# A change to a kernel

A Trainium2 kernel in raw Bass. Each change is traced through the code before it is run; then its result is given, and at the end why.

## The inputs

From the reference program:

~~~python
kernel_name = 'mk_gnn_resnorm_d1_gnn_r8_304728'
_drawn_inputs = setup_inputs
def setup_inputs(seed: int=0):
    np.random.seed(seed)
    _w = jnp.asarray
    def _rec_inputs():
        import jax
        import jax.numpy as jnp
        _gk = jax.random.key(seed)
        x = -0.000202 + 1 * jax.random.normal(jax.random.fold_in(_gk, 1), (12500, 64), jnp.float32)
        src = jax.random.randint(jax.random.fold_in(_gk, 2), (400000,), 0, 12500, jnp.int32)
        dst = jax.random.randint(jax.random.fold_in(_gk, 3), (400000,), 0, 12500, jnp.int32)
        _o = jnp.argsort(dst, stable=True)
        src = src[_o]
        dst = dst[_o]
        edge_attr_16 = 0.000196303 + 1.00016 * jax.random.normal(jax.random.fold_in(_gk, 11), (400000, 16), jnp.float32)
        return (x, src, dst, edge_attr_16)
    x, src, dst, edge_attr_16 = _rec_inputs()
    def _L0_gnn_setup():
        import jax, jax.numpy as jnp
        import numpy as np
        N_NODES = 12500
        N_EDGES = 200000
        HIDDEN = 64
        EDGE_DIM = 16
        key = jax.random.key(seed)
        ks = jax.random.split(key, 9)
        x = jax.random.normal(ks[0], (N_NODES, HIDDEN), dtype=jnp.float32)
        edge_index = jax.random.randint(ks[1], (2, N_EDGES), 0, N_NODES, dtype=jnp.int32)
        edge_attr = jax.random.normal(ks[2], (N_EDGES, EDGE_DIM), dtype=jnp.float32)
        s1 = 1.0 / np.sqrt(HIDDEN * 2 + EDGE_DIM)
        s2 = 1.0 / np.sqrt(HIDDEN)
        s3 = 1.0 / np.sqrt(HIDDEN * 2)
        W1 = jax.random.uniform(ks[3], (HIDDEN * 2 + EDGE_DIM, HIDDEN), jnp.float32, -s1, s1)
        b1 = jax.random.uniform(ks[4], (HIDDEN,), jnp.float32, -s1, s1)
        W2 = jax.random.uniform(ks[5], (HIDDEN, HIDDEN), jnp.float32, -s2, s2)
        b2 = jax.random.uniform(ks[6], (HIDDEN,), jnp.float32, -s2, s2)
        W3 = jax.random.uniform(ks[7], (HIDDEN * 2, HIDDEN), jnp.float32, -s3, s3)
        b3 = jax.random.uniform(ks[8], (HIDDEN,), jnp.float32, -s3, s3)
        return {'x': x, 'edge_index': edge_index, 'edge_attr': edge_attr, 'W1': W1, 'b1': b1, 'W2': W2, 'b2': b2, 'W3': W3, 'b3': b3}
    _L0_gnn_all = _L0_gnn_setup()
    _L0_gnn_in = {k: v for k, v in _L0_gnn_all.items() if k in ('W1', 'b1', 'W2', 'b2', 'W3', 'b3')}
    del _L0_gnn_all
    return {'x': x, 'src': src, 'dst': dst, 'edge_attr_16': edge_attr_16, 'L0_gnn_W1': _L0_gnn_in['W1'], 'L0_gnn_b1': _L0_gnn_in['b1'], 'L0_gnn_W2': _L0_gnn_in['W2'], 'L0_gnn_b2': _L0_gnn_in['b2'], 'L0_gnn_W3': _L0_gnn_in['W3'], 'L0_gnn_b3': _L0_gnn_in['b3']}
def setup_inputs(seed=0):
    import zlib
    import numpy as np
    out = dict(_drawn_inputs(seed))
    spreads = {}
    factors = {}
    for name, (base, spread) in spreads.items():
        noise = np.random.default_rng([zlib.crc32(name.encode()), seed]).standard_normal(out[name].shape)
        drawn = base * np.exp(spread * noise) if base else spread * noise
        out[name] = jnp.asarray(drawn.astype(out[name].dtype))
    for name, factor in factors.items():
        out[name] = (out[name] * factor).astype(out[name].dtype)
    return out
~~~

## The kernel

This version passes the check below. Parts that the changes do not touch are left out, as marked.

~~~python
import concourse.bass as bass
import concourse.mybir as mybir
from contextlib import ExitStack
def gnn_layer(nc, x, src, dst, edge_attr, W1, b1, W2, b2, W3, b3, out):
    F32, I32, F32R = mybir.dt.float32, mybir.dt.int32, mybir.dt.float32r
    ALU, ACT, AX = mybir.AluOpType, mybir.ActivationFunctionType, mybir.AxisListType
    P = 128
    N, H = x.shape
    E, D = edge_attr.shape
    T = 8
    HT = T // 2
    G = P * T
    FULL = E // G
    TT = (E - FULL * G) // P
    assert 0 < TT < T and E == FULL * G + TT * P and 2 * H == P and T * D == P
    NG = FULL + 1
    WIN = P - H - D
    LASTW = N - WIN
    IOTA, KEYS = slice(WIN, 2 * WIN), slice(2 * WIN, 2 * WIN + P)
    UPD = slice(KEYS.stop, HT * P)
    OH, XS, EA = slice(0, WIN), slice(WIN, WIN + H), slice(WIN + H, P)
    NT = -(-N // P)
    NPAD = NT * P
    N0 = (NT - 1) * P
    NREM = N - N0
    EPS = 1e-5
    C = HT * P
    B = 24
    BODIES = FULL // B
    S = 12
    CH = 8
    RING = 3
    NW = 6
    LEAD = 4
    CHUNKS = FULL // CH
    assert B % S == 0 and B == CH * RING and B % NW == 0 and FULL - CHUNKS * CH < CH - 1 and FULL > BODIES * B
    LT = B * G * N // (E * P)
    LN = LT * P
    PER_GROUP = LN // B
    LOTS = BODIES - 1
    LAST_T = NT - LOTS * LT
    SETTLED = 4
    LOT_READ, LOT_SUM, LOT_SILU, LOT_MEAN, LOT_SQ, LOT_STD, LOT_NORM, LOT_STORE = 8, (9, 10), 12, 12, 13, 21, 22, 23
    LOT_LOAD = 2
    LH = LT // 2
    assert LN % B == 0 and LT % 2 == 0 and LAST_T == T and LT < T and SETTLED <= LOT_READ - 2
    QF = FULL // P
    QR = FULL - QF * P
    Q = QF + 1
    PER_BODY = 22
    PICKED = T - 1
    PARTS = 2
    ROW_SETS = 3
    HB = C // H
    ROUNDS = 2
    PICK_BANKS = 3
    PLACES = ROUNDS * HB
    SETS = -(-NT // PLACES)
    PIECES = [(r, c) for r in range(ROUNDS) for c in range(SETS) if c * PLACES + r * HB < NT]
    NP = len(PIECES)
    FIRST = 3
    ROW_MASK, PLACE_SHIFT = P - 1, (PLACES - 1).bit_length()
    PLACE_MASK = P * (PLACES - 1)
    SET_MASK = P * ((1 << (SETS - 1).bit_length()) - 1)
    assert 1 << PLACE_SHIFT == PLACES and (SET_MASK + P) * PLACES > NPAD and SETS * P <= 1024
    def spot(piece):
        return FIRST + piece * B // (PER_BODY * NP)
    def ended(n, r):
        return n * NP + max(j for j, (of, _) in enumerate(PIECES) if of == r)
    PICKS = 0
    while spot(ended(PICKS, ROUNDS - 1)) + LEAD + 1 < FULL:
        PICKS += 1
    BEGUN = [spot(n * NP) for n in range(PICKS)]
    TARGET = [spot(ended(n, ROUNDS - 1)) + LEAD + 1 for n in range(PICKS)]
    PICK_OF = {g: n for n, g in enumerate(TARGET)}
    assert len(set(BEGUN)) == len(PICK_OF) == PICKS and all(e - NP * (ROW_SETS - 1) < n * NP for n in range(PICKS)
                                                            for e in [ended(n, ROUNDS - 1)])
    KEYS_IN, ROWS_IN = ({b - back: n for n, b in enumerate(BEGUN)} for back in (2, 2))
    FIND_IN = {BEGUN[n] - 3: TARGET[n] // CH for n in range(PICKS) if n == 0 or TARGET[n - 1] // CH < TARGET[n] // CH}
    HALF_STEP = PER_BODY * NP // (2 * B)
    def read_in(n, r):
        e = ended(n, r)
        return spot(e) - (e < HALF_STEP or spot(e - HALF_STEP) < spot(e))
    READ_IN = {}
    for n in range(PICKS):
        for r in range(ROUNDS):
            READ_IN.setdefault(read_in(n, r), []).append((n, r))
    def ended_by(g, n, r):
        return spot(ended(n, r)) <= g
    def picked(g):
        return g in PICK_OF
    FETCH = range(S + 2, LEAD - 1, -1)
    ROWS = -(-P // len(FETCH))
    def fetched(g):
        return g % S == 0 and 2 * S <= g < FULL
    def fetched_tile(g):
        return T - 1 - picked(g)
    ROWS_OF = {g - S - 6: g for g in range(FULL) if fetched(g)}
    def tiles_of(g):
        return TT if g == FULL else T - picked(g) - fetched(g)
    def rows_landed(k, v):
        def upto(g):
            return sum(tiles_of(h) for h in range(g % S, g + 1, S))
        return 16 * upto(k * B + v)
    ctx = ExitStack()
    with ctx:
        def sb(name, shape, dt=F32):
            return ctx.enter_context(nc.sbuf_tensor(name, shape, dt))
        def pb(name, banks=()):
            return ctx.enter_context(nc.psum_tensor(name, [P, *banks, C], F32))
        def sem(name):
            return ctx.enter_context(nc.semaphore(name))
        node_d = nc.dram_tensor("node_terms", [NPAD, 2 * H], F32, kind="Internal").ap()
        sums = sb("sums", [P, NPAD])
        parts = sb("parts", [P, PARTS, NT, H], F32R)
        edge_in = sb("edge_in", [P, S, T, P])
        src_i = sb("src_i", [P, RING, CH, T], I32)
        dst_i = sb("dst_i", [P, RING, CH, T], I32)
        ea = sb("ea", [P, RING, CH, T * D])
        dst_g = sums[:, 0:Q * G].bitcast(I32).rearrange("p (q e) -> p q e", e=G)
        xs = sums[:, Q * G:Q * G + NT * H].rearrange("p (k f) -> p k f", f=H)
        changes = [sums[:, Q * G + NT * H + i * G:Q * G + NT * H + (i + 1) * G] for i in range(2)]
        assert (Q + 2) * G + NT * H <= NPAD
        X_AT, X_END = Q * G, Q * G + NT * H
        X_MID = (X_AT + X_END) // 2
        CHECKED = 5 + 3 * (Q + 1)
        CASTS = 12
        ident = sb("ident", [P, P])
        iota = sb("iota", [P, P])
        ones = sb("ones", [P, P])
        zero_col = sb("zero_col", [P, 1])
        w_in = sb("w_in", [P, NW, H])
        w_dst = sb("w_dst", [P, H])
        w_node = sb("w_node", [P, 2, 2, H])
        b_node = sb("b_node", [P, 2, H])
        w2_bd = sb("w2_bd", [P, P])
        w3a = sb("w3a", [P, H])
        b1_col = sb("b1_col", [P, 1])
        b2_rep = sb("b2_rep", [P, H])
        base_bc = sb("base_bc", [P, Q * P])
        row_i = sb("row_i", [1, 2, P], I32)
        base_i = sb("base_i", [1, Q * P], I32)
        no_node = sb("no_node", [P, T], I32)
        hi = sb("hi", [P, Q])
        lo = sb("lo", [P, Q])
        base_g = sb("base_g", [P, Q])
        base_diag = sb("base_diag", [P, Q, P])
        early = sb("early", [P, Q])
        outside = sb("outside", [P, 2])
        outside_all = sb("outside_all", [2, 1])
# ... lines 151 to 204 left out
        s_ea = [sem(f"ea_loaded{q}") for q in range(RING)]
        s_row_i = [sem(f"row_indices_loaded{j}") for j in range(2)]
        s_fetched = [[sem(f"rows_fetched{j}_{o}") for o in range(2)] for j in range(2)]
        s_tail = sem("tail_src_loaded")
# ... lines 209 to 254 left out
            def __init__(self, of):
                self.term, self.x = sem(f"{of}_term_loaded"), sem(f"{of}_x_loaded")
                self.read, self.summed, self.z3 = sem(f"{of}_read"), sem(f"{of}_summed"), sem(f"{of}_z3_done")
                self.upd, self.res, self.tot = sem(f"{of}_update_done"), sem(f"{of}_residual_added"), sem(f"{of}_features_summed")
                self.cen, self.sq, self.sqr = sem(f"{of}_centred"), sem(f"{of}_squared"), sem(f"{of}_squares_summed")
                self.var, self.std, self.rstd = sem(f"{of}_variance_done"), sem(f"{of}_std_done"), sem(f"{of}_rstd_done")
                self.norm, self.out = sem(f"{of}_normalised"), sem(f"{of}_stored")
# ... lines 262 to 264 left out
        ANY = 2
        SRC, DST = 0, 1
        REST = CHUNKS * CH
# ... lines 268 to 280 left out
        BANKS = [(k, min(k + HT, NT)) for k in range(0, NT, HT)]
# ... lines 282 to 284 left out
        def row(w):
            return w.rearrange("(a n) -> a n", a=1)
        def column(w):
            return w.rearrange("(n a) -> n a", a=1)
        msg_all = msg[:, :, :, :].rearrange("p c a f -> p (c a f)")
        def done(k, v):
            return k * B + (v + 1)
        def ring(v):
            return v // CH % RING, v % CH
        def fetch_of(g):
            n = g // S - 2
            return n % 2, n // 2
        def loaded(k, v):
            return k * 16 + 16 * (v // B + 1)
        @block.sync
        def _(sp):
            def load_chunk(c, q):
                sp.dma_start(src_i[:, q, :, :], src_c[c]).then_inc(s_src[q], 16)
                sp.dma_start(dst_i[:, q, :, :], dst_c[c]).then_inc(s_dst[q], 16)
                sp.dma_start(ea[:, q, :, :], ea_c[c]).then_inc(s_ea[q], 16)
            def load_rest(q):
                many = FULL - REST
                sp.dma_start(src_i[:, q, 0:many, :], src_r).then_inc(s_src[q], 16)
                sp.dma_start(dst_i[:, q, 0:many, :], dst_r).then_inc(s_dst[q], 16)
                sp.dma_start(ea[:, q, 0:many, :], ea_r).then_inc(s_ea[q], 16)
                sp.dma_start(src_i[:, q, many, 0:TT], src_t).then_inc(s_tail, 16)
                sp.dma_start(dst_i[:, q, many, 0:TT], dst_t).then_inc(s_tail_dst, 16)
                sp.dma_start(dst_i[:, q, many, TT:T], no_node[:, TT:T]).then_inc(s_tail_dst, 16)
                sp.dma_start(ea[:, q, many, 0:TT * D], ea_t).then_inc(s_tail_ea, 16)
# ... lines 314 to 331 left out
            load_chunk(2, 2)
            for n, (a, b) in enumerate(BANKS):
                sp.wait_ge(s_nodec, n + 1)
                sp.dma_start(node_v[:, a:b, :],
# ... lines 336 to 339 left out
            def load_window(g, w):
                at = sp.value_load(base_i[0:1, bass.ds(g, 1)], min_val=0, max_val=LASTW)
                sp.dma_start(w_in[OH, w, :], node_d[bass.ds(at, WIN), 0:H]).then_inc(s_win[w], 16)
            def load_lot(n, b):
                sp.wait_ge(lots.out, n * 16 + 16)
                sp.dma_start(y[:, 0:LT, :], x[bass.ds(b * LN, LN), :].rearrange("(k p) f -> p k f", p=P)).then_inc(lots.x, 16)
                sp.dma_start(term[:, 0:LT, :],
                             node_d[bass.ds(b * LN, LN), H:2 * H].rearrange("(k p) f -> p k f", p=P)).then_inc(lots.term, 16)
            def store_lot(n, b):
                sp.wait_ge(lots.norm, n + 1)
                sp.dma_start(out[bass.ds(b * LN, LN), :].rearrange("(k p) f -> p k f", p=P), y[:, 0:LT, :]).then_inc(lots.out, 16)
            def load_row_indices(g):
                j, _ = fetch_of(g)
                sp.dma_start(row_i[0:1, j, :], src_v[g:g + 1, :, fetched_tile(g)],
                             allow_slow_non_contiguous=True).then_inc(s_row_i[j], 16)
            def body(k, with_lot=True, last=False):
                for u in range(B):
                    sp.wait_ge(s_z1, done(k, u))
# ... lines 358 to 362 left out
                    if u % CH == CH - 1:
                        if not last:
                            load_chunk(k * RING + (RING + u // CH), u // CH)
                        elif u < CH:
                            load_rest(u // CH)
                    if with_lot and u == LOT_STORE:
                        store_lot(k - 1, k - 1)
            def redo(first):
                with sp.Fori(0, LOTS) as b:
                    load_lot(b + first, b)
                    store_lot(b + first, b)
                sp.wait_ge(lots.out, 16 * (first + LOTS + 1))
            for n in range(2):
                sp.wait_ge(s_noded[n], 16 * len(BANKS[n::2]))
            with sp.If(general == 0):
                for g in range(NW):
                    load_window(g, g)
                body(0, with_lot=False)
                for k in range(1, BODIES - 1):
                    body(k)
                body(BODIES - 1, last=True)
                for g in range(BODIES * B + NW, NG):
                    sp.wait_ge(s_z1, g - NW + 1)
# ... lines 386 to 390 left out
            with sp.Else():
# ... lines 392 to 396 left out
                def load_any(g):
                    sp.dma_start(src_i[:, 0, 0, :], src_v[g]).then_inc(a_load, 16)
                    sp.dma_start(dst_i[:, 0, 0, :], dst_v[g]).then_inc(a_load, 16)
                    sp.dma_start(ea[:, 0, 0, :], ea_v[g]).then_inc(a_load, 16)
                load_any(0)
                with sp.Fori(1, FULL) as g:
                    sp.wait_ge(a_added, g * NT)
                    sp.nop(nofuse=True)
                    load_any(g)
                sp.wait_ge(a_added, FULL * NT)
# ... lines 407 to 410 left out
                redo(0)
            first = LOTS * LT
            sp.dma_start(y[:, 0:LAST_T - 1, :], x[first * P:N0, :].rearrange("(k p) f -> p k f", p=P)).then_inc(final.x, 16)
            sp.dma_start(y[0:NREM, LAST_T - 1, :], x[N0:N, :]).then_inc(final.x, 16)
            sp.dma_start(term[:, :, :], node_v[:, first:NT, H:2 * H]).then_inc(final.term, 16)
            sp.wait_ge(final.norm, 1)
            sp.dma_start(out[first * P:N0, :].rearrange("(k p) f -> p k f", p=P), y[:, 0:LAST_T - 1, :]).then_inc(final.out, 16)
            sp.dma_start(out[N0:N, :], y[0:NREM, LAST_T - 1, :]).then_inc(final.out, 16)
            sp.wait_ge(final.out, 32)
        @block.gpsimd
        def _(pool):
# ... lines 422 to 425 left out
            nc.gpsimd.iota(iota[:], pattern=[[1, P]], base=0, channel_multiplier=0,
                           allow_small_or_imprecise_dtypes=True).then_inc(s_const, 1)
            nc.gpsimd.iota(early[:], pattern=[[P * PER_GROUP, Q]], base=-PER_GROUP * SETTLED, channel_multiplier=PER_GROUP,
                           allow_small_or_imprecise_dtypes=True).then_inc(s_const, 1)
            nc.gpsimd.iota(key_of[:], pattern=[[P, SETS]], base=0, channel_multiplier=1,
                           allow_small_or_imprecise_dtypes=True).then_inc(s_const, 1)
            nc.gpsimd.iota(place_of[:], pattern=[[P, PLACES]], base=0, channel_multiplier=0,
                           allow_small_or_imprecise_dtypes=True).then_inc(s_const, 1)
            def gather(indices, to_slot, tiles, arrived):
                for t in range(tiles):
                    pool.indirect_dma_start(
                        out=edge_in[:, to_slot, t, XS], out_offset=None, in_=x[:, :],
                        in_offset=bass.IndirectOffsetOnAxis(ap=indices[:, t:t + 1], axis=0),
                    ).then_inc(arrived, 16)
            def fill(k, v, tiles):
                q, column_of = ring(v)
                if column_of == 0:
                    pool.wait_ge(s_src[q], loaded(k, v))
                    pool.nop(nofuse=True)
                gather(src_i[:, q, column_of, :], v % S, tiles, s_xg[v % S])
            for g in range(S):
# ... lines 447 to 449 left out
            with pool.If(general == 0):
                def refill(k, v, tiles):
                    pool.wait_ge(s_in_T, done(k, v - S))
                    pool.nop(nofuse=True)
                    fill(k, v, tiles)
                for g in range(S, FULL):
# ... lines 456 to 459 left out
            with pool.Else():
                def gather_both(tiles):
                    gather(src_i[:, 0, 0, :], SRC, tiles, a_gath[SRC])
                    gather(dst_i[:, 0, 0, :], DST, tiles, a_gath[DST])
                with pool.Fori(0, FULL) as g:
                    pool.wait_ge(a_load, g * 48 + 48)
                    pool.nop(nofuse=True)
                    gather_both(T)
                pool.wait_ge(a_load, FULL * 48 + 48)
                gather_both(TT)
        @block.scalar
        def _(act):
# ... lines 472 to 477 left out
                loads += [(w_node[half, a, 0, :], W1[H:2 * H, :]), (w_node[half, a, 1, :], W3[0:H, :]),
                          (w3a[half, :], W3[H:2 * H, :]), (w2_bd[half, half], W2), (b1_col[half, :], column(b1))]
            loads += [(b2_rep[:, :], row(b2).to_broadcast([P, H])), (b_node[:, 1, :], row(b3).to_broadcast([P, H]))]
            assert len(loads) == n_weights
            for to, of in loads:
                act.dma_start(to, of).then_inc(s_w, 16)
            nc.scalar.activation(tables[:, :], zero_col[:, :], ACT.Silu, bias=zero_col[:, :])
            def cast(n):
                a, b = BANKS[n]
                nc.scalar.copy(parts[:, 0, a:b, :], xs[:, a:b, :]).then_inc(s_cast, 1)
            act.wait_ge(s_x, 16 * 2)
            for n in range(CASTS):
                cast(n)
            for n, (a, b) in enumerate(BANKS):
                act.wait_ge(s_xT, n + 1)
                if n >= 2:
                    act.wait_ge(s_node, n - 1)
                nc.scalar.copy(in_T[:, n % 2, 0:(b - a) * H], in_ps[:, n % 2, 0:(b - a) * H]).then_inc(s_xTc, 1)
                if n + CASTS < len(BANKS):
                    cast(n + CASTS)
                elif n == len(BANKS) - CASTS:
                    act.wait_ge(s_chk, CHECKED)
                    nc.scalar.copy(sums[:, 0:X_AT], zero_col[:, :].to_broadcast([P, X_AT]))
                elif n == len(BANKS) - CASTS + 4:
                    nc.scalar.copy(sums[:, X_END:NPAD], zero_col[:, :].to_broadcast([P, NPAD - X_END])).then_inc(s_clear, 1)
            act.wait_ge(s_split, len(BANKS))
            nc.scalar.copy(sums[:, X_AT:X_MID], zero_col[:, :].to_broadcast([P, X_MID - X_AT])).then_inc(s_clear, 1)
            def place_ea(k, v, tail=False):
                q, column_of = ring(v)
                act.wait_ge(s_ea[q], loaded(k, v))
                if tail:
                    act.wait_ge(s_tail_ea, 16)
                nc.scalar.copy(edge_in[:, v % S, :, EA],
                               ea[:, q, column_of, :].rearrange("p (t d) -> p t d", d=D)).then_inc(s_eac, 1)
            def copy_inputs(k, v):
                act.wait_ge(s_in_T, done(k, v))
                nc.scalar.copy(in_T[:, :, :], in_ps[:, :, :]).then_inc(s_in_c, 1)
            def first_silu(k, v):
                act.wait_ge(s_z1, done(k, v))
                nc.scalar.activation(h_T[:, :], z_ps[v % 2][:, :], ACT.Silu, bias=b1_col[:, :]).then_inc(s_h, 1)
            def second_silu(k, v):
                act.wait_ge(s_biased, done(k, v))
                nc.scalar.activation(z_ps[v % 2][:, :], z_ps[v % 2][:, :], ACT.Silu, bias=zero_col[:, :]).then_inc(s_msg, 1)
            act.wait_ge(s_flag, 1)
            general = act.value_load(flags_i[0:1, 0:1], min_val=0, max_val=1)
            late = act.value_load(flags_i[1:2, 0:1], min_val=0, max_val=1)
            def read_lot(n, b):
                nc.scalar.copy(lot_T[:, :], sums[:, bass.ds(b * LN, LN)]).then_inc(lots.read, 1)
            def update(of, n, m):
                act.wait_ge(of.summed, n * 2 + 2)
                nc.scalar.activation(term[:, 0:m, :], term[:, 0:m, :], ACT.Silu, bias=zero_col[:, :]).then_inc(of.upd, 1)
            def deviation(of, n, m):
                act.wait_ge(of.var, n + 1)
                nc.scalar.activation(rstd[:, 0:m], var[:, 0:m], ACT.Sqrt).then_inc(of.std, 1)
                nc.scalar.activation(tables[:, :], zero_col[:, :], ACT.Silu, bias=zero_col[:, :])
            def fetch_rows(g, part):
                j, before = fetch_of(g)
                rows = range(part * ROWS, min(part * ROWS + ROWS, P))
                if part == 0:
                    act.wait_ge(s_row_i[j], before * 16 + 16)
                    act.nop(nofuse=True)
                act.load(row_regs[0:len(rows)], row_i[0:1, j, rows.start:rows.stop])
                for reg, r in zip(row_regs, rows):
                    of = act.snap(reg, min_val=0, max_val=N - 1)
                    act.dma_start(edge_in[r:r + 1, g % S, fetched_tile(g), XS], x[bass.ds(of, 1), :]).then_inc(s_fetched[j][r % 2], 16)
            def step(g):
                k, u = g // B, g % B
                with_lot = 0 < k < BODIES
                second_silu(0, g)
                first_silu(0, g + 1)
                if g + 2 <= FULL:
                    copy_inputs(0, g + 2)
                if g + LEAD <= FULL:
                    place_ea(0, g + LEAD, tail=g + LEAD == FULL)
                for part, ahead in enumerate(FETCH):
                    if fetched(g + ahead):
                        fetch_rows(g + ahead, part)
                if with_lot and u == LOT_READ:
                    act.wait_ge(s_added, done(0, g - 2))
                    read_lot(k - 1, k - 1)
                if with_lot and u == LOT_SILU:
                    update(lots, k - 1, LT)
                if with_lot and u == LOT_STD:
                    deviation(lots, k - 1, LT)
            def redo(first):
                with act.Fori(0, LOTS) as b:
                    act.wait_ge(s_sums, 1)
                    read_lot(b + first, b)
                    update(lots, b + first, LT)
                    deviation(lots, b + first, LT)
            row_regs = [act.alloc_register(f"row{i}") for i in range(ROWS)]
            with act.If(general == 0):
                for g in range(LEAD):
                    place_ea(0, g)
                copy_inputs(0, 0)
                first_silu(0, 0)
                copy_inputs(0, 1)
                for g in range(FULL):
                    step(g)
                second_silu(0, FULL)
                with act.If(late == 1):
                    redo(LOTS)
            with act.Else():
                def any_group(g, loaded_to, tiles):
                    act.wait_ge(a_load, loaded_to)
                    nc.scalar.copy(edge_in[:, SRC, 0:tiles, EA],
                                   ea[:, 0, 0, 0:tiles * D].rearrange("p (t d) -> p t d", d=D)).then_inc(a_eac, 1)
                    act.wait_ge(a_z1, g + 1)
                    nc.scalar.activation(h_T[:, :], z1_ps[:, :], ACT.Silu, bias=b1_col[:, :]).then_inc(a_h, 1)
                    act.wait_ge(a_biased, g + 1)
                    nc.scalar.activation(msg_all, msg_all, ACT.Silu, bias=zero_col[:, :]).then_inc(a_msg, 1)
                act.wait_ge(a_clear, 1)
                with act.Fori(0, FULL) as g:
                    any_group(g, g * 48 + 48, T)
                any_group(FULL, FULL * 48 + 48, TT)
                redo(0)
            update(final, 0, LAST_T)
            deviation(final, 0, LAST_T)
        @block.vector
        def _(dve):
            steps = [0]
            def step_of(ins):
                ins.then_inc(s_chk, 1)
                steps[0] += 1
                dve.wait_ge(s_chk, steps[0])
            nc.vector.memset(dst_g[:, QF, :], N - 1)
            nc.vector.memset(xs[:, NT - 1, :], 0.0).then_inc(s_zeroed, 1)
            nc.vector.memset(w_in[OH, :, :], 0.0)
            nc.vector.memset(w_dst[:, :], 0.0)
            nc.vector.memset(w_node[:, :, :, :], 0.0)
            nc.vector.memset(b_node[:, :, :], 0.0)
            nc.vector.memset(w2_bd[:, :], 0.0)
# ... lines 610 to 626 left out
            nc.vector.tensor_sub(hi[:, :], hi[:, :], base_g[:, :])
            nc.vector.tensor_scalar(early[:, :], early[:, :], float(PER_GROUP * (FULL - SETTLED)), None, ALU.min)
            step_of(nc.vector.tensor_sub(lo[:, :], base_g[:, :], lo[:, :]))
            nc.vector.tensor_sub(early[:, :], early[:, :], base_g[:, :])
            step_of(nc.vector.scalar_tensor_tensor(out=hi[:, :], in0=hi[:, :], scalar=float(1 - WIN), in1=lo[:, :],
                                                   op0=ALU.add, op1=ALU.max))
            nc.vector.tensor_reduce(outside[:, 0:1], hi[:, :], AX.X, ALU.max)
            step_of(nc.vector.tensor_tensor(early[:, :], early[:, :], hi[:, :], ALU.max))
            def most_changes(dst_of, n, to, out_of):
                rows = dst_of.shape[1]
                changed = to[:, 0:rows * (n - 1)].rearrange("p (r t) -> p r t", t=n - 1)
                many = to[:, rows * (n - 1):rows * n]
                step_of(nc.vector.tensor_tensor(changed, dst_of[:, :, 1:n], dst_of[:, :, 0:n - 1], ALU.not_equal))
                step_of(nc.vector.tensor_reduce(many, changed, AX.X, ALU.add))
                step_of(nc.vector.tensor_reduce(out_of, many, AX.X, ALU.max))
# ... lines 642 to 645 left out
            step_of(nc.vector.scalar_tensor_tensor(out=outside[:, 0:1], in0=ends_all[:, :], scalar=-1.0, in1=outside[:, 0:1],
                                                   op0=ALU.add, op1=ALU.max))
            step_of(nc.vector.tensor_reduce(outside[:, 1:2], early[:, :], AX.X, ALU.max))
            dve.wait_ge(s_out_T, 1)
            step_of(nc.vector.tensor_reduce(outside_all[:, :], z2_ps[0:2, 0:P], AX.X, ALU.max))
# ... lines 651 to 655 left out
            dve.wait_ge(s_w, 16 * n_weights)
            for n, (a, b) in enumerate(BANKS):
                first, second = (parts[:, i, a:b, :] for i in range(PARTS))
                dve.wait_ge(s_cast, n + 1)
                nc.vector.tensor_sub(second, xs[:, a:b, :], first).then_inc(s_split, 1)
                dve.wait_ge(s_node, n + 1)
                if n >= 2:
                    dve.wait_ge(s_noded[n % 2], 16 * (n // 2))
                nc.vector.tensor_add(staged[n % 2][:, 0:(b - a) * P].rearrange("p (k c) -> p k c", c=P),
                                     pick_ps[n % 2][:, 0:(b - a) * P].rearrange("p (k c) -> p k c", c=P),
                                     b_node[:, :, :].rearrange("p a f -> p (a f)").unsqueeze(1).to_broadcast([P, b - a, P])
                                     ).then_inc(s_nodec, 1)
            dve.wait_ge(s_split, len(BANKS))
            nc.vector.memset(sums[:, X_MID:X_END], 0.0).then_inc(s_clear, 1)
            def window_start(g):
                return dve.value_load(base_i[0:1, bass.ds(g, 1)], min_val=0, max_val=LASTW)
            def prepare(k, v, tail=False):
                q, column_of = ring(v)
                c = v // CH
                if column_of == 0:
                    n = FULL - REST + 1 if v == REST else CH
                    dve.wait_ge(s_dst[q], loaded(k, v))
                    if v == REST:
                        dve.wait_ge(s_tail_dst, 16 * 2)
                    nc.vector.tensor_tensor(dst_rel[:, c % 2, 0:n, :], dst_i[:, q, 0:n, :],
                                            base_bc[:, v:v + n].unsqueeze(2).to_broadcast([P, n, T]), ALU.subtract).then_inc(s_rel, 1)
                    dve.wait_ge(s_rel, c + 1)
                    nc.vector.tensor_tensor(beyond[:, c % 2, 0:n, :], dst_rel[:, c % 2, 0:n, :],
                                            dst_rel[:, c % 2, 0:n, 0:1].to_broadcast([P, n, T]), ALU.not_equal).then_inc(s_beyond, 1)
                nc.vector.tensor_tensor(
                    edge_in[:, v % S, :, OH], agg_ps[:, IOTA].unsqueeze(1).to_broadcast([P, T, WIN]),
                    dst_rel[:, c % 2, column_of, :].unsqueeze(2).to_broadcast([P, T, WIN]), ALU.is_equal).then_inc(s_oh, 1)
            def bias_z2():
                return nc.vector.tensor_add(msg[:, :, :, :].rearrange("p c a f -> p (c a) f"),
                                            z2_ps[:, :].rearrange("p (k f) -> p k f", f=H),
                                            b2_rep[:, :].unsqueeze(1).to_broadcast([P, T, H]))
            def add_bias(k, v):
                dve.wait_ge(s_z2, done(k, v))
                z2 = z_ps[v % 2][:, :].rearrange("p (k f) -> p k f", f=H)
                nc.vector.tensor_add(z2, z2, b2_rep[:, :].unsqueeze(1).to_broadcast([P, T, H])).then_inc(s_biased, 1)
            def pair_messages(k, v, tail=False):
                dve.wait_ge(s_msg, done(k, v))
                if tail:
                    for tile in range(TT, T):
                        at = tile % HT * P + tile // HT * H
                        ins = nc.vector.memset(z_ps[v % 2][:, at:at + H], 0.0)
                    ins.then_inc(s_cut, 1)
                    dve.wait_ge(s_cut, 1)
                nc.vector.tensor_reduce(every[:, :], z_ps[v % 2][:, :].rearrange("p (k f) -> p f k", f=H),
                                        AX.X, ALU.add).then_inc(s_every, 1)
                dve.wait_ge(s_every, done(k, v))
                dve.wait_ge(s_beyond, v // CH + 1)
                messages = z_ps[v % 2][:, :].rearrange("p (c a f) -> p c a f", a=2, f=H)
                nc.vector.tensor_mul(messages, messages,
                                     beyond[:, v // CH % 2, v % CH, :].rearrange("p (a c) -> p c a", a=2).unsqueeze(3).to_broadcast([P, HT, 2, H])
                                     ).then_inc(s_masked, 1)
                dve.wait_ge(s_masked, done(k, v))
                nc.vector.tensor_reduce(pair[:, v % 2, 1, :], z_ps[v % 2][:, :].rearrange("p (k f) -> p f k", f=H),
                                        AX.X, ALU.add).then_inc(s_other, 1)
                dve.wait_ge(s_other, done(k, v))
                nc.vector.tensor_sub(pair[:, v % 2, 0, :], every[:, :], pair[:, v % 2, 1, :]).then_inc(s_pair, 1)
            def add_messages(k, v):
                at = window_start(k * B + v)
                if v == 0:
                    dve.wait_ge(s_clear, 3)
                dve.wait_ge(s_agg, done(k, v))
                window = sums[:, bass.ds(at, WIN)]
                nc.vector.tensor_add(window, window, agg_ps[:, OH]).then_inc(s_added, 1)
            def find_rows(c):
                q = c % RING
                dve.wait_ge(s_src[q], 16 * (c // RING + 1))
                of = src_i[:, q, :, PICKED]
                nc.vector.tensor_scalar(find_i[:, 0, :], of, ROW_MASK, None, ALU.bitwise_and).then_inc(s_find, 1)
                nc.vector.tensor_scalar(find_i[:, 1, :], of, PLACE_SHIFT, SET_MASK, ALU.logical_shift_right,
                                        ALU.bitwise_and).then_inc(s_find, 1)
                nc.vector.tensor_scalar(find_i[:, 2, :], of, PLACE_MASK, None, ALU.bitwise_and).then_inc(s_find, 1)
                dve.wait_ge(s_find, (c - TARGET[0] // CH) * 3 + 3)
                nc.vector.tensor_tensor(find_key[:, c % 2, :], find_i[:, 0, :], find_i[:, 1, :], ALU.add).then_inc(s_found, 1)
                nc.vector.tensor_copy(find_place[:, :], find_i[:, 2, :]).then_inc(s_found, 1)
                dve.wait_ge(s_found, (c - TARGET[0] // CH) * 2 + 2)
                for r in range(ROUNDS):
                    nc.vector.tensor_tensor(hot_place[r][:, c % 2, :, :],
                                            place_of[:, r * HB:r * HB + HB].unsqueeze(1).to_broadcast([P, CH, HB]),
                                            find_place[:, :].unsqueeze(2).to_broadcast([P, CH, HB]), ALU.is_equal)
            def make_rows(n):
                dve.wait_ge(s_keys, n + 1)
                nc.vector.tensor_tensor(rows_T[:, n % ROW_SETS, :, :], agg_ps[:, KEYS].unsqueeze(1).to_broadcast([P, SETS, P]),
                                        key_of[:, :].unsqueeze(2).to_broadcast([P, SETS, P]), ALU.is_equal).then_inc(s_rowsT, 1)
            def pick(n, r):
                at = n * ROUNDS + r
                dve.wait_ge(s_round, at + 1)
                rows = pick_ps[at % PICK_BANKS][:, :].rearrange("p (k f) -> p k f", f=H)
                hot = hot_place[r][:, TARGET[n] // CH % 2, TARGET[n] % CH, :].unsqueeze(2).to_broadcast([P, HB, H])
                if r == 0:
                    if n:
                        dve.wait_ge(s_row, n)
                    nc.vector.tensor_mul(kept[:, :, :], rows, hot).then_inc(s_picked, 1)
                else:
                    dve.wait_ge(s_picked, at)
                    dve.nop(nofuse=True)
                    nc.vector.copy_predicated(kept[:, :, :], hot, rows).then_inc(s_picked, 1)
                    dve.wait_ge(s_picked, at + 1)
                    nc.vector.tensor_reduce(edge_in[:, TARGET[n] % S, PICKED, XS], kept[:, :, :].rearrange("p k f -> p f k"),
                                            AX.X, ALU.add).then_inc(s_row, 1)
            dve.wait_ge(s_flag, 1)
            general = dve.value_load(flags_i[0:1, 0:1], min_val=0, max_val=1)
            late = dve.value_load(flags_i[1:2, 0:1], min_val=0, max_val=1)
            def add_term(of, n, a, b, ps, z3, by):
                dve.wait_ge(of.z3, z3)
                dve.wait_ge(of.term, n * 16 + 16)
                nc.vector.tensor_add(term[:, a:b, :], term[:, a:b, :], ps.rearrange("p (k f) -> p k f", f=H)).then_inc(of.summed, by)
            def mean(of, n, m, x_loaded):
                dve.wait_ge(of.upd, n + 1)
                dve.wait_ge(of.x, x_loaded)
                nc.vector.tensor_add(y[:, 0:m, :], y[:, 0:m, :], term[:, 0:m, :]).then_inc(of.res, 1)
                dve.wait_ge(of.res, n + 1)
                nc.vector.tensor_reduce(total[:, 0:m], y[:, 0:m, :], AX.X, ALU.add).then_inc(of.tot, 1)
            def squares(of, n, m):
                dve.wait_ge(of.tot, n + 1)
                nc.vector.scalar_tensor_tensor(out=y[:, 0:m, :], in0=total[:, 0:m].unsqueeze(2).to_broadcast([P, m, H]),
                                               scalar=-1.0 / H, in1=y[:, 0:m, :], op0=ALU.mult, op1=ALU.add).then_inc(of.cen, 1)
                dve.wait_ge(of.cen, n + 1)
                nc.vector.tensor_mul(term[:, 0:m, :], y[:, 0:m, :], y[:, 0:m, :]).then_inc(of.sq, 1)
            def variance(of, n, m):
                dve.wait_ge(of.sq, n + 1)
                nc.vector.tensor_reduce(var[:, 0:m], term[:, 0:m, :], AX.X, ALU.add).then_inc(of.sqr, 1)
                dve.wait_ge(of.sqr, n + 1)
                nc.vector.tensor_scalar(var[:, 0:m], var[:, 0:m], 1.0 / H, EPS, ALU.mult, ALU.add).then_inc(of.var, 1)
            def normalise(of, n, m):
                dve.wait_ge(of.std, n + 1)
                nc.vector.reciprocal(rstd[:, 0:m], rstd[:, 0:m]).then_inc(of.rstd, 1)
                dve.wait_ge(of.rstd, n + 1)
                nc.vector.tensor_mul(y[:, 0:m, :], y[:, 0:m, :],
                                     rstd[:, 0:m].unsqueeze(2).to_broadcast([P, m, H])).then_inc(of.norm, 1)
            def step(g):
                k, u = g // B, g % B
                with_lot = 0 < k < BODIES
                for n, r in READ_IN.get(g, ()):
                    if ended_by(g, n, r):
                        pick(n, r)
                add_bias(0, g + 1)
                pair_messages(0, g + 1, tail=g + 1 == FULL)
                for n, r in READ_IN.get(g, ()):
                    if not ended_by(g, n, r):
                        pick(n, r)
                if g in FIND_IN:
                    find_rows(FIND_IN[g])
                dve.wait_ge(s_agg, done(0, g))
                if g + LEAD <= FULL:
                    prepare(0, g + LEAD, tail=g + LEAD == FULL)
                if g in ROWS_IN:
                    make_rows(ROWS_IN[g])
                if with_lot and u in LOT_SUM:
                    half = LOT_SUM.index(u)
                    add_term(lots, k - 1, half * LH, half * LH + LH, agg_ps[:, UPD.start:UPD.start + LH * H],
                             k * 2 - 1 + half, 1)
                if 0 < (g + 1) // B < BODIES and (g + 1) % B == LOT_READ:
                    dve.wait_ge(lots.read, (g + 1) // B)
                add_messages(0, g)
                if with_lot and u == LOT_MEAN:
                    mean(lots, k - 1, LT, k * 16)
                if with_lot and u == LOT_SQ:
                    squares(lots, k - 1, LT)
                if with_lot and u == LOT_SQ + 1:
                    variance(lots, k - 1, LT)
                if with_lot and u == LOT_NORM:
                    normalise(lots, k - 1, LT)
            def redo(first):
                with dve.Fori(0, LOTS) as b:
                    add_term(lots, b + first, 0, LT, pick_ps[0][:, 0:LT * H], b * 2 + (first * 2 + 2), 2)
                    mean(lots, b + first, LT, (b + first) * 16 + 16)
                    squares(lots, b + first, LT)
                    variance(lots, b + first, LT)
                    normalise(lots, b + first, LT)
            with dve.If(general == 0):
                for g in range(LEAD):
                    if g >= 2:
                        dve.wait_ge(s_oh, g - 1)
                    prepare(0, g)
                add_bias(0, 0)
                pair_messages(0, 0)
                for g in range(FULL):
                    step(g)
                add_messages(0, FULL)
                dve.wait_ge(s_added, NG)
                nc.vector.memset(done_mark[:, :], 0.0).then_inc(s_sums, 1)
                with dve.If(late == 1):
                    redo(LOTS)
            with dve.Else():
                any_tiles = edge_in[:, ANY, :, :]
                def any_group(g, loaded_to, tiles):
                    if tiles < T:
                        dve.wait_ge(a_rel, FULL * (NT + 1))
                        nc.vector.memset(dst_rel[:, 0, 0, tiles:T], -1.0)
                    dve.wait_ge(a_load, loaded_to)
                    nc.vector.tensor_copy(dst_rel[:, 0, 0, 0:tiles], dst_i[:, 0, 0, 0:tiles]).then_inc(a_rel, 1)
                    for ends in (SRC, DST):
                        dve.wait_ge(a_T, g * 2 + (ends + 1))
                        nc.vector.tensor_copy(in_T[:, 0, :], in_ps[:, 0, :])
                        nc.vector.tensor_copy(in_T[:, 1, :], in_ps[:, 1, :]).then_inc(a_Tc, 1)
                    dve.wait_ge(a_z2, g + 1)
                    bias_z2().then_inc(a_biased, 1)
                    with dve.Fori(0, NT) as k:
                        dve.wait_ge(a_rel, g * (NT + 1) + k + 1)
                        nc.vector.tensor_tensor(
                            any_tiles, iota[:, :].unsqueeze(1).to_broadcast([P, T, P]),
                            dst_rel[:, 0, 0, :].unsqueeze(2).to_broadcast([P, T, P]), ALU.is_equal).then_inc(a_oh, 1)
                        dve.wait_ge(a_oh, g * NT + k + 1)
                        nc.vector.tensor_scalar(dst_rel[:, 0, 0, :], dst_rel[:, 0, 0, :], float(-P), None,
                                                ALU.add).then_inc(a_rel, 1)
                        dve.wait_ge(a_agg, g * NT + k + 1)
                        window = sums[H:P, bass.ds(k * P, P)]
                        nc.vector.tensor_add(window, window, agg_ps[H:P, 0:P]).then_inc(a_added, 1)
                dve.wait_ge(s_clear, 3)
                for s in range(S):
# ... lines 871 to 884 left out
        def _(pe):
            pe.wait_ge(s_ident, 2)
            pe.wait_ge(s_chk, 2)
            nc.tensor.matmul(z1_ps[:, 0:Q * P], ones[:, :], base_diag[:, :, :].rearrange("p q c -> p (q c)"),
                             start=True, stop=True).then_inc(s_base, 1)
            pe.wait_ge(s_chk, CHECKED + 3)
            nc.tensor.transpose(z2_ps[0:2, 0:P], outside[:, :], ident[:, :]).then_inc(s_out_T, 1)
            pe.wait_ge(s_x, 16 * 2)
            pe.wait_ge(s_w, 16 * n_weights)
            for n in range(len(BANKS) + 1):
                if n < len(BANKS):
                    a, b = BANKS[n]
                    if n >= 2:
# ... lines 898 to 902 left out
                if n:
# ... lines 904 to 907 left out
                    for j in range((b - a) // 2):
                        last = nc.tensor.matmul(pick_ps[(n - 1) % 2][:, j * 2 * P:(j + 1) * 2 * P],
                                                in_T[:, (n - 1) % 2, j * P:(j + 1) * P],
                                                w_node[:, :, :, :].rearrange("p a b f -> p (a b f)"), start=True, stop=True)
                    last.then_inc(s_node, 1)
            pe.wait_ge(s_nodec, len(BANKS))
            pe.wait_ge(s_flag, 1)
            def transpose_tiles(s):
                for t in range(T):
                    last = nc.tensor.transpose(in_ps[:, t // HT, t % HT * P:(t % HT + 1) * P],
                                               edge_in[:, s, t, :], ident[:, :])
                return last
            def transpose_inputs(k, v):
                pe.wait_ge(s_oh, done(k, v))
                pe.wait_ge(s_eac, done(k, v))
                pe.wait_ge(s_xg[v % S], rows_landed(k, v))
                if picked(k * B + v):
                    pe.wait_ge(s_row, PICK_OF[k * B + v] + 1)
                if fetched(v):
                    j, before = fetch_of(v)
                    for odd in range(2):
                        pe.wait_ge(s_fetched[j][odd], (before + 1) * (P // 2 * 16))
                transpose_tiles(v % S).then_inc(s_in_T, 1)
            def first_layer(k, v):
                pe.wait_ge(s_win[v % NW], k * (16 * (B // NW)) + 16 * (v // NW + 1))
                pe.wait_ge(s_in_c, done(k, v))
                if v >= 2:
                    wait_for_pair(k, v - 2)
                nc.tensor.matmul(z_ps[v % 2][0:H, :], w_in[:, v % NW, :], in_T[:, 0, :], start=True, stop=True)
                nc.tensor.matmul(z_ps[v % 2][H:P, :], w_in[:, v % NW, :], in_T[:, 1, :], start=True, stop=True).then_inc(s_z1, 1)
            def by_edges(to):
                for c in range(HT):
                    last = nc.tensor.matmul(to[:, c * P:(c + 1) * P], h_T[:, c * P:(c + 1) * P], w2_bd[:, :],
                                            start=True, stop=True)
                return last
            def second_layer(k, v):
                pe.wait_ge(s_h, done(k, v))
                by_edges(z_ps[v % 2]).then_inc(s_z2, 1)
            def spread_keys(n):
                c = TARGET[n] // CH
                pe.wait_ge(s_found, (c - TARGET[0] // CH) * 2 + 2)
                nc.tensor.matmul(agg_ps[:, KEYS], find_key[:, c % 2, TARGET[n] % CH:TARGET[n] % CH + 1].to_broadcast([P, P]),
                                 ident_r[:, :], start=True, stop=True).then_inc(s_keys, 1)
            def wait_for_pair(k, v):
                pe.wait_ge(s_pair, done(k, v))
            def sum_messages(k, v, tail=False):
                for i, tile in ((0, 0), (1, TT - 1 if tail else T - 1)):
                    last = nc.tensor.matmul(agg_ps[i * H:(i + 1) * H, OH], pair[:, v % 2, i, :], edge_in[:, v % S, tile, OH],
                                            start=True, stop=True)
                last.then_inc(s_agg, 1)
            def pick_piece(n, piece):
# ... lines 959 to 964 left out
                if c == 0 and at >= PICK_BANKS:
                    pe.wait_ge(s_picked, at - PICK_BANKS + 1)
                done_with = (r, c + 1) not in PIECES
                for j in range(PARTS):
                    last = nc.tensor.matmul(pick_ps[at % PICK_BANKS][:, 0:(b - a) * H], rows_T[:, n % ROW_SETS, c, :],
# ... lines 970 to 973 left out
            def pieces(g):
                for piece in range(PICKS * NP):
                    if spot(piece) == g:
                        pick_piece(piece // NP, piece % NP)
            general = pe.value_load(flags_i[0:1, 0:1], min_val=0, max_val=1)
            late = pe.value_load(flags_i[1:2, 0:1], min_val=0, max_val=1)
            def update(of, ps, lot, m, by):
                for t in range(m):
                    last = nc.tensor.matmul(ps[:, t * H:(t + 1) * H], lot[:, t * P:(t + 1) * P], w3a[:, :],
                                            start=True, stop=True)
                last.then_inc(of.z3, by)
            def sum_up(g):
                k, u = g // B, g % B
                wait_for_pair(0, g)
                if g:
                    pe.wait_ge(s_added, done(0, g - 1))
                if g in KEYS_IN:
                    spread_keys(KEYS_IN[g])
                if 0 < k < BODIES and u in LOT_SUM:
                    half = LOT_SUM.index(u)
                    pe.wait_ge(lots.read, k)
                    update(lots, agg_ps[:, UPD], lot_T[:, half * LH * P:(half + 1) * LH * P], LH, 1)
                sum_messages(0, g, tail=g == FULL)
            def step(g):
                if g:
                    sum_up(g - 1)
                first_layer(0, g + 1)
                if g + 2 <= FULL:
                    transpose_inputs(0, g + 2)
                pieces(g)
                second_layer(0, g + 1)
            def redo(first):
                with pe.Fori(0, LOTS) as b:
                    pe.wait_ge(lots.read, b + (first + 1))
                    update(lots, pick_ps[0], lot_T, LT, 2)
                pe.wait_ge(lots.summed, (first + LOTS) * 2)
            with pe.If(general == 0):
                transpose_inputs(0, 0)
# ... lines 1012 to 1021 left out
            with pe.Else():
                def any_group(g, gathered):
# ... lines 1024 to 1034 left out
                    pe.wait_ge(a_msg, g + 1)
                    pe.nop(nofuse=True)
                    with pe.Fori(0, NT) as k:
                        pe.wait_ge(a_oh, g * NT + k + 1)
# ... lines 1039 to 1048 left out
_INS = ["x", "src", "dst", "edge_attr_16", "L0_gnn_W1", "L0_gnn_b1", "L0_gnn_W2", "L0_gnn_b2", "L0_gnn_W3", "L0_gnn_b3"]
def kernel(**inputs):
# ... lines 1051 to 1053 left out
    from concourse.bass_utils import run_bass_kernel_spmd as _run
    nc = _bacc.Bacc("TRN2", target_bir_lowering=False, num_devices=1)
    arrays, args = {}, []
    for name in _INS:
        a = _np.ascontiguousarray(inputs[name])
        arrays[f"in_{name}_dram"] = a
        args.append(nc.dram_tensor(f"in_{name}_dram", a.shape, _mybir.dt.from_np(a.dtype), kind="ExternalInput").ap())
    out = nc.dram_tensor("out_0_dram", inputs["x"].shape, _mybir.dt.float32, kind="ExternalOutput").ap()
# ... lines 1062 to 1065 left out
~~~

## The check

Each version is built for the chip and then run in the instruction-level simulator with its race detector on. The run must end, and the outputs must be finite and agree with the reference within bounds. A version can fail by a data race, a semaphore race, a deadlock, NaN or inf, wrong values, a read of memory that it has not written, or a refusal by the build. The simulator fills memory that was never written with NaN and refuses most reads of bytes that still belong to an earlier tile.

## Change 1, to the kernel above

~~~diff
--- before.py
+++ after.py
@@ -91,6 +91,7 @@
         return g in PICK_OF
     FETCH = range(S + 2, LEAD - 1, -1)
     ROWS = -(-P // len(FETCH))
+    EARLY = 4
     def fetched(g):
         return g % S == 0 and 2 * S <= g < FULL
     def fetched_tile(g):
@@ -530,28 +531,32 @@
                 act.wait_ge(of.var, n + 1)
                 nc.scalar.activation(rstd[:, 0:m], var[:, 0:m], ACT.Sqrt).then_inc(of.std, 1)
                 nc.scalar.activation(tables[:, :], zero_col[:, :], ACT.Silu, bias=zero_col[:, :])
-            def fetch_rows(g, part):
+            def fetch_rows(g, part, first, to):
                 j, before = fetch_of(g)
                 rows = range(part * ROWS, min(part * ROWS + ROWS, P))
-                if part == 0:
-                    act.wait_ge(s_row_i[j], before * 16 + 16)
-                    act.nop(nofuse=True)
-                act.load(row_regs[0:len(rows)], row_i[0:1, j, rows.start:rows.stop])
-                for reg, r in zip(row_regs, rows):
+                if first == 0:
+                    if part == 0:
+                        act.wait_ge(s_row_i[j], before * 16 + 16)
+                        act.nop(nofuse=True)
+                    act.load(row_regs[0:len(rows)], row_i[0:1, j, rows.start:rows.stop])
+                for reg, r in list(zip(row_regs, rows))[first:to]:
                     of = act.snap(reg, min_val=0, max_val=N - 1)
                     act.dma_start(edge_in[r:r + 1, g % S, fetched_tile(g), XS], x[bass.ds(of, 1), :]).then_inc(s_fetched[j][r % 2], 16)
+            def fetch_for(g, first, to):
+                for part, ahead in enumerate(FETCH):
+                    if fetched(g + ahead):
+                        fetch_rows(g + ahead, part, first, to)
             def step(g):
                 k, u = g // B, g % B
                 with_lot = 0 < k < BODIES
                 second_silu(0, g)
+                fetch_for(g, 0, EARLY)
                 first_silu(0, g + 1)
                 if g + 2 <= FULL:
                     copy_inputs(0, g + 2)
                 if g + LEAD <= FULL:
                     place_ea(0, g + LEAD, tail=g + LEAD == FULL)
-                for part, ahead in enumerate(FETCH):
-                    if fetched(g + ahead):
-                        fetch_rows(g + ahead, part)
+                fetch_for(g, EARLY, ROWS)
                 if with_lot and u == LOT_READ:
                     act.wait_ge(s_added, done(0, g - 2))
                     read_lot(k - 1, k - 1)
@@ -794,12 +799,6 @@
                     if ended_by(g, n, r):
                         pick(n, r)
                 add_bias(0, g + 1)
-                pair_messages(0, g + 1, tail=g + 1 == FULL)
-                for n, r in READ_IN.get(g, ()):
-                    if not ended_by(g, n, r):
-                        pick(n, r)
-                if g in FIND_IN:
-                    find_rows(FIND_IN[g])
                 dve.wait_ge(s_agg, done(0, g))
                 if g + LEAD <= FULL:
                     prepare(0, g + LEAD, tail=g + LEAD == FULL)
@@ -812,6 +811,12 @@
                 if 0 < (g + 1) // B < BODIES and (g + 1) % B == LOT_READ:
                     dve.wait_ge(lots.read, (g + 1) // B)
                 add_messages(0, g)
+                pair_messages(0, g + 1, tail=g + 1 == FULL)
+                for n, r in READ_IN.get(g, ()):
+                    if not ended_by(g, n, r):
+                        pick(n, r)
+                if g in FIND_IN:
+                    find_rows(FIND_IN[g])
                 if with_lot and u == LOT_MEAN:
                     mean(lots, k - 1, LT, k * 16)
                 if with_lot and u == LOT_SQ:
~~~

### Trace

1. The diff, in order.
 - `EARLY = 4`: a new constant.
 - `fetch_rows` gains `first, to`. The `s_row_i` wait and the `act.load` into `row_regs` run only when `first == 0`, and only rows `[first:to]` are issued. It touches `row_i`, `row_regs`, `edge_in[..., XS]` and `s_fetched`.
 - `fetch_for` wraps the loop over `FETCH`.
 - ACT `step`: `fetch_for(g, 0, EARLY)` goes between `second_silu(0, g)` and `first_silu(0, g + 1)`. `fetch_for(g, EARLY, ROWS)` stands where the loop was.
 - DVE `step`: `pair_messages(0, g + 1)`, the late picks and `find_rows` move from before the `s_agg` wait to after `add_messages(0, g)`. They touch `z_ps`, `every`, `pair`, `beyond`, `pick_ps`, `kept`, `hot_place`, `edge_in` (the picks with r = 1), `src_i`, `place_of`, `find_i`, `find_place`, `find_key`.

2. Row counts. `FETCH = range(14, 3, -1)` has 11 values, so `ROWS = ceil(128/11) = 12`. Parts 0 to 9 hold 12 rows each; part 10 holds rows 120 to 127. A part now issues 4 early, then 8 (4 for part 10), 128 in all. The split keeps `r % 2` balanced, so each `s_fetched` semaphore still gets 64 increments of 16, matching `(before + 1) * (P // 2 * 16)`. The counts close.

3. Do the registers survive between the halves? `fetched` needs `g % 12 == 0`, and 11 consecutive `ahead` values contain at most one multiple of 12, so one part is active per step. No other `act.load` into `row_regs` lies between the halves, and each register is snapped after the load. The values are those of the same part.

4. Can the DVE move deadlock? DVE step g now waits for `s_agg >= g + 1` before `pair_messages(g + 1)`. That increment comes from `sum_messages(g)`, in PE step g+1, which waits for `s_pair` of g and `s_added` of g-1; both come from DVE step g-1. For g = 0, `pair_messages(0, 0)` runs before the loop and `s_added` is not awaited. For a middle g = 31, pair 31 was made at the end of step 30. At the end, pair FULL follows `add_messages(FULL - 1)`, and `sum_up(FULL)` needs exactly those. `first_layer(g + 1)` waits for pair g-1, made in DVE step g-2. No cycle in the printed lines; the PE tail loop is not printed.

5. Does the lot wait close a cycle? At g = 31 (`(g + 1) % 24 == 8`), DVE waits for `lots.read >= 1` before `add_messages(31)` and, now, before `pair_messages(32)`. ACT's `read_lot` is in step 32, after `second_silu(32)` (bias done in DVE step 31), `first_silu(33)` and `copy_inputs(34)`. Those need PE step 32: `sum_up(31)` wants pair 31 and `s_added` of 30, and `first_layer(33)` wants pair 31. Nothing wants pair 32. That cycle does not exist.

6. Late picks and `find_rows`. `NP` is 13, with about 11.9 pieces a step. A late pick in DVE step g reads a round that ends in PE step g+1. PE reaches it after `sum_up(g)`, which wants nothing from the moved code of step g. Of the picks, a new round waits only for the one three rounds back. `find_rows` runs in step `BEGUN - 3` and `spread_keys` in `sum_up(BEGUN - 2)`, one PE step later than the `s_agg` now awaited before it. These orders hold.

7. Memory on DVE. `prepare(g + 4)` may now write `beyond` before `pair_messages(g + 1)` reads it. A write happens when g+4 = 8c, and the reader is then in chunk c-1, the other parity. `pair[(g + 1) % 2]` was last read by `sum_messages(g - 1)`, already covered by `s_agg`. PE writes `agg_ps` again only after `s_added` of g, which follows all reads of that bank in DVE step g; the moved code touches `z_ps` and `pick_ps`. `z_ps[(g + 1) % 2]` is rewritten by `first_layer(g + 3)` only after pair g+1. The DVE hunk leaves no unordered access.

8. The early fetch: which slot does it write, and who still reads it? The write is `edge_in[r:r + 1, g % S, fetched_tile(g), XS]`, with S = 12. Part 0 has `ahead = 14 = S + 2`, so in ACT step g the target is group g+14, whose slot is `(g + 14) % 12 = (g + 2) % 12`. That is the slot of group g+2. The first trip is g = 10: group 24 is fetched into slot 0 while slot 0 holds group 12.

9. When is group 12 read? `transpose_inputs(0, 12)` runs in PE step 10, and `transpose_tiles` reads `edge_in[:, 0, t, :]` for all eight t, so XS of the fetched tile is included. In the version before, the fetch of step 10 came after `copy_inputs(0, 12)`, whose `act.wait_ge(s_in_T, done(k, v))` waits for 13. That wait proved the slot had been read.

10. Does anything before the new position give the same order? ACT in step 10 has passed `second_silu(0, 10)`, which waits for `s_biased >= 11`. `add_bias(10)` waits for `s_z2 >= 11`, from `second_layer(10)` in PE step 9. So PE is known only through step 9, whose transpose was for group 11. ACT's own latest `s_in_T` wait is 12, from `copy_inputs(11)`. `transpose_inputs(12)` lies later, after `sum_up(9)` and `first_layer(11)`.

11. Could `s_row_i` close it? Part 0 waits for `before * 16 + 16`, here 16. The issuing lines in SP's body are left out, but `ROWS_OF = {g - S - 6: g ...}` places the load for group 24 at key 6, where SP has waited for a z1 count several groups earlier. The index load reads `src_v` and writes `row_i`; it is not designed to follow group 12's transpose. `act.load` and `nop` give no wait on PE. Nor does the DMA itself: the Trainium skill says DMA engines do not wait on semaphores, and that any wait happens on the issuing sequencer before dispatch. Once ACT issues the four transfers, nothing holds rows 0 to 3.

12. The other occupant of those bytes is the writer of group 12's rows. Group 12 is not `fetched` (`g >= 24` is required), so Pool's gather writes tile 7, or tile 6 if a picked group 24 moves the target, unless DVE picks that tile. Group 12's gather completes on `s_xg[0]`, which ACT does not await. Thus both the earlier write and the transpose's read can overlap the new write. Later trips repeat the fault: g = 22 writes group 36's rows into slot 0 while group 24 awaits its transpose.

13. Other parts. Part 1 has `ahead = 13`, so it writes the slot of group g+1. ACT already waited for `s_in_T` of g+1 in `copy_inputs(g + 1)` during step g-1. Parts 2 to 10 are safer still. Only the four rows of part 0 are exposed.

14. Weighing. The DVE reordering is ordered by `s_agg`, `s_pair` and `s_added`, with no cycle found. The early part of the fetch passes ahead of the one wait that released its slot, at g = 10 and every 12 groups after. The missing order holds on every schedule. Wrong values could follow if group 12 picked up group 24's rows, but the race detector should meet the unordered DMA write against PE's transpose read first. The forecast is a data race on `edge_in`.

Verdict before the run: it fails with a data race (chance of passing: 4 in 100).

### Result

The version failed with a data race.

~~~text
RaceCondition: Single-core race (core 0)
WRITE(edge_in) without proper synchronization with prior op READ(edge_in) which is PE instruction #468, but this WRITE is only synchronized with PE instructions through #456. The current op is SDMA packets on HWDGE queue of Activation (qActDynamicHW) engines 0 (#25 on engine 0).
Prior Instruction I-64220 :  PE Matmult out=[dt.float32@in_ps_set+768:[[1024, 128], [1, 128]]] in=[dt.float32@ident_set:[[128, 128], [1, 128]], dt.float32@edge_in_set+768:[[12288, 128], [1, 128]]] start_tensor_calc=True stop_tensor_calc=True is_transpose=True tile_size=(128, 128) tile_position=(0, 0) 
Current Instruction I-15832 : ACT DMACopy out=[dt.float32@edge_in_set+816:[[12288, 1], [1, 64]], R64[Activation_bcreg0_lo:Activation_bcreg0_hi]] in=[dt.float32@in_x_dram_set:R[Activation_tmp_15830][[64, 1], [1, 64]], R64[Activation_bcreg0_lo:Activation_bcreg0_hi]] queue=qActDynamicHW mode=Copy oob_is_err=True cce_op=AluOpType.bypass single_packet=False ant_dge_precooked=True  update:S[rows_fetched0_0]+=16
~~~

## Trying a fix

Steps 8 to 13 found this fault. The write at `edge_in_set+816` is tile 6's XS, overlapping the read at `edge_in_set+768`, PE instruction #468; PE is known only through #456. The repair gives part 0 its old place after `copy_inputs`, avoiding a stall before `first_silu`.

~~~diff
--- before.py
+++ after.py
@@ -545,6 +545,6 @@
             def fetch_for(g, first, to):
                 for part, ahead in enumerate(FETCH):
-                    if fetched(g + ahead):
-                        fetch_rows(g + ahead, part, first, to)
+                    if fetched(g + ahead) and (part or first):
+                        fetch_rows(g + ahead, part, first if part else 0, to)
             def step(g):
                 k, u = g // B, g % B
~~~

Part 0 is skipped in the early call and issues all 12 rows in the later one, behind `copy_inputs(g + 2)` and its `s_in_T` wait; its index wait and register load still run once. Parts 1 to 10 keep their early rows, covered by `copy_inputs(g + 1)` a step before. The total stays 128 rows and 64 increments per parity. The remaining risk is a fault in the DVE reordering or at left-out lines that the first race hid; the traced waits make that unlikely. Chance of passing: 88 in 100.

The patched version passed the check.

The run confirms that the race is gone with the moved vector-engine block still in place; the patched version was not run on a chip. The patch cures the fault by putting part 0's DMAs back behind the wait that releases their slot. It gives up the early issue of part 0's four rows and keeps that of parts 1 to 10.

## Why change 1 failed

The rule comes from the code: rows for group g+14 may be issued only after the transpose of group g+2 has read the slot that they take, which a wait for its `s_in_T` count, or for an increment ordered after that count, proves. In the kernel that passed, `act.wait_ge(s_in_T, done(k, v))` in `copy_inputs(0, g + 2)` stood before every row DMA of the step and protected these bytes.

The Trainium skill says that unsynchronised access to the same memory is a real hazard, so a chip could transpose group 24's rows for group 12 (not run).

The trace in hindsight. Steps 8 to 10 decided it, and they hold: slot (g + 2) % 12, group 12's transpose in PE step 10, and ACT's last `s_in_T` wait at 12 rather than 13. The result settles the tile that step 12 left open: tile 6. This agrees with `TARGET`, which contains both 12 and 24, so group 24's fetched tile is 6, and Pool gathers group 12's tile 6. Step 11 leaned partly on left-out SP lines, and step 4 noted that PE's tail loop is not printed. Step 12's second overlap, with Pool's earlier gather write, is not named by the message; the patched version closes it too, because the transpose waits for `s_xg` before it raises the `s_in_T` count that ACT awaits. The failing run stopped at the first row fetch, so it cannot clear the moved DVE block of steps 4 to 7. The patched version keeps that block and passed, which agrees with those steps.

To carry over. When part of a DMA issue is moved ahead of other work on its engine, check each part's target slot against the waits it now precedes; the part with the longest lookahead may depend on a wait inside the code it overtook.
